# A change to a kernel

A Trainium2 kernel in raw Bass. Each change is traced through the code before it is run; then its result is given, and at the end why.

## The inputs

From the reference program:

~~~python
kernel_name = 'mk_adaln_d1_jaxref_r2_9c056e'
~~~

The reference program's inputs, by name, type and shape:

~~~text
L0_attn_x: float32 [8, 1024, 512]
L0_attn_wq: float32 [4, 512, 128]
L0_attn_wk: float32 [4, 512, 128]
L0_attn_wv: float32 [4, 512, 128]
L0_attn_wo: float32 [512, 512]
L0_ffn_W1: float32 [512, 2048]
L0_ffn_b1: float32 [2048]
L0_ffn_W2: float32 [2048, 512]
L0_ffn_b2: float32 [512]
L0_c: float32 [8, 512]
L0_wmod: float32 [512, 3072]
~~~

## The kernel

This version passes the check below. Parts that the changes do not touch are left out, as marked.

~~~python
from contextlib import ExitStack
import numpy as np
import concourse.bass as bass
from concourse import mybir
F32 = mybir.dt.float32
F32R = mybir.dt.float32r
BF16 = mybir.dt.bfloat16
ALU = mybir.AluOpType
ACT = mybir.ActivationFunctionType
AX = mybir.AxisListType
P = 128
B, T, D = 8, 1024, 512
H, DH = 4, 128
INTER = 2048
KB = D // P
NT = T // P
IB = INTER // P
ROT = DH // 2
HALF = ROT // 2
QKV = 3 * DH
EPS = 1e-5
GATE_MIN = 0.25
MASKED = -1e30
STEPS = H * NT
CHUNKS = NT + NT // 2
GT = 4
GROUPS = NT // GT
SA, CA, GA, SB, CB, GB, B2G = range(7)
WO_STEP = [1, 2, 4, 5, 7, 8, 10, 11]
LN_STEP = [17, 19, 21, 23, 25, 26, 28, 30]
TAIL_STEPS = 14
# ... lines 32 to 36 left out
def p_column(i):
    return P * (i * (i + 1) // 2)
def chunks_of(i):
    return [2 * i, 2 * i + 1] if i < NT // 2 else [NT // 2 + i]
class Step:
    def __init__(self, b, k, kind):
        self.b, self.k, self.kind = b, k, kind
        self.h, self.i = divmod(k, NT)
        self.n = b * STEPS + k
        self.scores = kind != "tail"
        self.project = self.has_project(k)
        self.natural = (kind not in ("first", "tail")) if k == 0 else self.has_project(k - 1)
        self.turn = kind != "tail" if k < 2 else self.has_project(k - 2)
        self.out = [j for j, s in enumerate(WO_STEP) if s == k] if kind != "first" else []
    def has_project(self, k):
        return self.kind in ("first", "middle") or (self.kind == "last" and k < STEPS - NT)
    def has_chunk(self, s):
        if s < NT:
            return not (self.kind == "first" and self.h == 0 or self.kind == "tail" and self.h > 0)
        return self.kind != "tail"
    def chunk_count(self, s):
        return self.b * (H * CHUNKS) + self.h * CHUNKS + s + 1 - NT
    def chunk(self, s):
        if s < 0:
            return 0, GT - 1, (self.h + 1) % 2
        if s < NT:
            return 1, s, (self.h + 1) % 2
        return 0, s - NT, self.h % 2
    def w1_pieces(self, schedule):
        before = 0 if self.kind == "last" else len(schedule["last"])
        return [before + m for m, k in enumerate(schedule.get(self.kind, [])) if k == self.k]
    def ln(self, step):
        known = self.kind in ("first", "middle") and self.k - step in LN_STEP
        return LN_STEP.index(self.k - step) if known else None
def batch_rows(engine, body):
    body(0, "first", STEPS)
    with engine.Fori(1, B - 1) as b:
        body(b, "middle", STEPS)
    body(B - 1, "last", STEPS)
    body(B, "tail", TAIL_STEPS)
def wait_alone(engine, semaphore, value, passed, at_least):
    value = value if isinstance(value, int) else engine.to_reg(value)
    engine.wait_ge(passed, at_least)
    engine.wait_ge(semaphore, value)
def prepare(nc, t, mod_table, w):
    with ExitStack() as ctx:
        def sb(name, shape, dt=F32):
            return ctx.enter_context(nc.sbuf_tensor(name, shape, dt))
        def sem(name):
            return ctx.enter_context(nc.semaphore(name))
        stage = sb("weight_stage", [P, 3, KB, H, DH])
        wmod = sb("wmod_stage", [P, KB, 6 * D])
        mask = sb("mask", [P, P])
        c_cols = sb("c_cols", [P, KB, B])
        e_cols = sb("e_cols", [P, KB, B])
        d_cols = sb("d_cols", [P, KB, B])
        r_cols = sb("r_cols", [P, KB, B])
        silu = sb("silu", [P, KB, B])
        rows = sb("mod_rows", [B, 7, D])
        b2_rows = sb("b2_rows", [B, D])
        mag = sb("gate_magnitude", [B, 2, D])
        sign = sb("gate_sign", [B, 2, D])
        acc = [ctx.enter_context(nc.psum_tensor(f"mod_acc{r}", [P, D], F32)) for r in range(6)]
        c_in = sem("c_loaded")
        const_in = sem("tables_loaded")
        wmod_in = [sem(f"wmod{k}_loaded") for k in range(KB)]
        stage_in = [sem(f"stage{j}_loaded") for j in range(3)]
        hi_made = sem("weight_hi_made")
        exp_done = sem("exp_done")
        chain = sem("vector_chain")
        silu_done = sem("silu_done")
        acc_done = sem("mod_rows_multiplied")
        shifts_done = sem("shift_rows_done")
        rows_done = sem("mod_rows_done")
        stored = sem("mod_rows_stored")
        finish = [GA, GB, CA, CB, SA, SB]
        block = ctx.enter_context(nc.Block())
        def parts(j, kb):
            cols = slice(j * DH, (j + 1) * DH)
            return w["wqkv_hi"][:, kb, :, cols], w["wqkv_lo"][:, kb, :, cols], 1.0 / DH if j == 0 else 1.0
        @block.sync
        def _(sp):
            for kb in range(KB):
                sp.dma_start(c_cols[:, kb, :], t["c"][:, kb * P:(kb + 1) * P].rearrange("b p -> p b"),
                             allow_slow_non_contiguous=True).then_inc(c_in, 16)
            for k in range(KB):
                sp.dma_start(wmod[:, k, :], t["wmod"][k * P:(k + 1) * P, :]).then_inc(wmod_in[k], 16)
            sp.dma_start(b2_rows[:], t["b2"].rearrange("(a d) -> a d", a=1).to_broadcast([B, D])).then_inc(const_in, 16)
            sp.dma_start(w["ident"][:], t["ident"]).then_inc(const_in, 16)
            sp.dma_start(mask[:], t["mask"]).then_inc(const_in, 16)
            for j, name in enumerate(("wq", "wk", "wv")):
                for kb in range(KB):
                    sp.dma_start(stage[:, j, kb, :, :],
                                 t[name][:, kb * P:(kb + 1) * P, :].rearrange("h p k -> p h k")).then_inc(stage_in[j], 16)
            sp.dma_start(w["cos"][:], t["cos"]).then_inc(const_in, 16)
            sp.dma_start(w["sin"][:], t["sin"]).then_inc(const_in, 16)
            sp.wait_ge(shifts_done, 2)
            sp.wait_ge(rows_done, 1)
            sp.dma_start(mod_table, rows[:]).then_inc(stored, 16)
            sp.wait_ge(const_in, 16 * 5)
            sp.wait_ge(stored, 16)
        @block.scalar
        def _(act):
            def weights_high(j):
                act.wait_ge(stage_in[j], 16 * KB)
                for kb in range(KB):
                    hi, _, factor = parts(j, kb)
                    act.activation(hi, stage[:, j, kb, :, :], ACT.Copy, scale=factor).then_inc(hi_made, 1)
            act.wait_ge(c_in, 16 * KB)
            act.activation(e_cols[:], c_cols[:], ACT.Exp, scale=-1.0).then_inc(exp_done, 1)
            weights_high(0)
            weights_high(1)
            for r in (SA, SB):
                act.wait_ge(acc_done, finish.index(r) + 1)
                act.activation(rows[:, r, :], acc[r][0:B, :], ACT.Copy).then_inc(shifts_done, 1)
            weights_high(2)
        @block.vector
        def _(dve):
            n = [0]
            def link(ins):
                n[0] += 1
                ins.then_inc(chain, 1)
                dve.wait_ge(chain, n[0])
            def weights_low(j):
                for kb in range(KB):
                    hi, lo, factor = parts(j, kb)
                    dve.wait_ge(hi_made, j * KB + kb + 1)
                    dve.scalar_tensor_tensor(out=lo, in0=stage[:, j, kb, :, :], scalar=factor,
                                             in1=hi.bitcast(F32), op0=ALU.mult, op1=ALU.subtract)
            dve.wait_ge(exp_done, 1)
            link(dve.tensor_scalar(d_cols[:], e_cols[:], 1.0, None, ALU.add))
            link(dve.reciprocal(r_cols[:], d_cols[:]))
            dve.tensor_tensor(silu[:], c_cols[:], r_cols[:], ALU.mult).then_inc(silu_done, 1)
            weights_low(0)
            weights_low(1)
            for j, r in enumerate((GA, GB)):
                dve.wait_ge(acc_done, finish.index(r) + 1)
                dve.tensor_scalar(mag[:, j, :], acc[r][0:B, :], -1.0, None, ALU.mult)
                link(dve.tensor_scalar(sign[:, j, :], acc[r][0:B, :], 0.0, 2.0, ALU.is_ge, ALU.mult))
                link(dve.tensor_tensor(mag[:, j, :], acc[r][0:B, :], mag[:, j, :], ALU.max))
                link(dve.tensor_scalar(mag[:, j, :], mag[:, j, :], GATE_MIN, None, ALU.max))
                link(dve.scalar_tensor_tensor(out=rows[:, r, :], in0=sign[:, j, :], scalar=-1.0,
                                              in1=mag[:, j, :], op0=ALU.add, op1=ALU.mult))
            for r in (CA, CB):
                dve.wait_ge(acc_done, finish.index(r) + 1)
                dve.tensor_scalar(rows[:, r, :], acc[r][0:B, :], 1.0, None, ALU.add)
            dve.wait_ge(const_in, 16 * 5)
            dve.tensor_tensor(rows[:, B2G, :], rows[:, GB, :], b2_rows[:], ALU.mult).then_inc(rows_done, 1)
            dve.tensor_copy(w["ident16"][:], w["ident"][:])
            dve.tensor_copy(w["mask16"][:], mask[:])
            weights_low(2)
        @block.tensor
        def _(pe):
            pe.wait_ge(silu_done, 1)
            for k in range(KB):
                pe.wait_ge(wmod_in[k], 16)
                for r in finish:
                    ins = pe.matmul(acc[r][0:B, :], silu[:, k, :], wmod[:, k, r * D:(r + 1) * D],
                                    start=(k == 0), stop=(k == KB - 1))
                    if k == KB - 1:
                        ins.then_inc(acc_done, 1)
def attention(nc, t, mod_table, x1, w, w1):
    x_tiles = t["x"].rearrange("b (i p) d -> b i p d", p=P)
    x1_tiles = x1.rearrange("b (i p) d -> b i p d", p=P)
    with ExitStack() as ctx:
        def sb(name, shape, dt=F32):
            return ctx.enter_context(nc.sbuf_tensor(name, shape, dt))
        def psum(name, shape):
            return ctx.enter_context(nc.psum_tensor(name, shape, F32))
        def sem(name):
            return ctx.enter_context(nc.semaphore(name))
        def pair(name, shape):
            return sb(name + "_hi", shape, F32R), sb(name + "_lo", shape, F32R)
        wqkv_hi, wqkv_lo, wo_hi, wo_lo = w["wqkv_hi"], w["wqkv_lo"], w["wo_hi"], w["wo_lo"]
        ident = w["ident"]
        hT_hi, hT_lo = w["hT_hi"], w["hT_lo"]
        qT_hi, qT_lo = pair("qT", [P, T])
# ... lines 214 to 288 left out
        def ln_tile(b, i):
            if isinstance(b, int) and b == 0:
                return probs[:, i * D:(i + 1) * D]
            return x_ln[:, i % 2, :]
        wo_stage = oT[:, :, 0:D]
        def w1_piece(matrix, m):
            kb, c = divmod(m * W1_PIECE, INTER)
            return matrix[:, kb, c:c + W1_PIECE]
        block = ctx.enter_context(nc.Block())
        @block.sync
        def _(sp):
            def load_w1(m):
                if m == 0:
                    sp.wait_ge(qkv_done, B * STEPS)
                if m >= W1_STAGES:
                    sp.wait_ge(w1_lo_made, m - W1_STAGES + 1)
                kb, c = divmod(m * W1_PIECE, INTER)
                sp.dma_start(w1["stage"][:, m % W1_STAGES, :],
                             t["W1"][kb * P:(kb + 1) * P, c:c + W1_PIECE]).then_inc(w1_in[m % W1_STAGES], 16)
            def load_ln(b, i):
                sp.wait_ge(ln_turned, b * NT + i - 1)
                sp.dma_start(x_ln[:, i % 2, :], x_tiles[b, i]).then_inc(x_ln_in[i % 2], 16)
            def load_ln_rows(b):
                if not (isinstance(b, int) and b == 0):
                    sp.wait_ge(normed, b * NT)
                sp.dma_start(row_ca[:], mod_table[b, CA, :].partition_broadcast(P)).then_inc(ln_rows_in, 16)
                sp.dma_start(row_sa[:], mod_table[b, SA, :].partition_broadcast(P)).then_inc(ln_rows_in, 16)
            def load_ga(b):
                if not (isinstance(b, int) and b == 0):
                    sp.wait_ge(gated_done, b * NT)
                sp.dma_start(row_ga[:], mod_table[b, GA, :].partition_broadcast(P)).then_inc(ga_in, 16)
            def load_res(b, i):
                if not (isinstance(b, int) and b == 0 and i < 2):
                    sp.wait_ge(x1_out[i % 2], b * (NT // 2 * 16) + i // 2 * 16)
                sp.dma_start(x_res[:, i % 2, :], x_tiles[b, i]).then_inc(x_res_in[i % 2], 16)
            def store(b, i):
                wait_alone(sp, x1_done, b * NT + i + 1, ga_in, 16)
                sp.dma_start(x1_tiles[b, i], x_res[:, i % 2, :]).then_inc(x1_out[i % 2], 16)
            for i in range(NT):
                if i == 2:
                    load_ln_rows(0)
                sp.dma_start(ln_tile(0, i), x_tiles[0, i]).then_inc(x_first_in[i], 16)
            for kb in range(KB):
                sp.dma_start(wo_stage[:, kb, :], t["wo"][kb * P:(kb + 1) * P, :]).then_inc(wo_in, 16)
            def body(b, kind, steps):
                for k in range(steps):
                    st = Step(b, k, kind)
                    if k == 1 and kind in ("first", "middle"):
                        load_ln_rows(b + 1)
                    for j in [j for j, s in enumerate(WO_STEP) if kind != "first" and s + 1 == k]:
                        store(b - 1, j)
                        if j + 2 < NT:
                            load_res(b - 1, j + 2)
                    if k == WO_STEP[-1] + 2 and kind != "tail":
                        load_ga(b)
                        load_res(b, 0)
                        load_res(b, 1)
                    t_ln = st.ln(-3)
                    if t_ln is not None:
                        load_ln(b + 1, t_ln)
                    for m in st.w1_pieces(W1_LOAD):
                        load_w1(m)
            batch_rows(sp, body)
            for j in range(2):
                sp.wait_ge(x1_out[j], 16 * B * NT // 2)
        @block.tensor
        def _(pe):
            def three(out, a_hi, a_lo, b_hi, b_lo, start, stop):
                pe.matmul(out, a_hi, b_hi, start=start, stop=False)
                pe.matmul(out, a_hi, b_lo, start=False, stop=False)
                return pe.matmul(out, a_lo, b_hi, start=False, stop=stop)
# ... lines 360 to 370 left out
            def turn(n, i):
                pe.wait_ge(rotated, n + 1)
                if not (isinstance(n, int) and n == 0):
                    pe.wait_ge(qk_lo_done, n)
                pe.transpose(turn_ps[:, 0:P], nat[:, i % 2, 0:DH], ident[:])
                pe.transpose(turn_ps[:, P:2 * P], nat[:, i % 2, DH:2 * DH], ident[:]).then_inc(turned, 1)
            def scores(st):
                i, par = st.i, st.h % 2
# ... lines 379 to 443 left out
            def body(b, kind, steps):
                for k in range(steps):
                    st = Step(b, k, kind)
                    i = st.i
                    nb, nh = (b + 1, 0) if st.h == H - 1 else (b, st.h + 1)
                    if kind == "tail" and k >= NT:
                        for j in st.out:
                            output(b - 1, j)
                        continue
                    if st.scores:
                        scores(st)
                    todo = chunks_of(i)
                    slot(st, todo[0])
                    if st.ln(0) is not None:
                        turn_ln(b + 1, st.ln(0))
                    if st.project:
                        project(nb, nh, i, range(0, KB // 2))
                    if st.turn:
                        turn(st.n + NT - 2, (i - 2) % NT)
                    if len(todo) > 1:
                        slot(st, todo[1])
                    if st.project:
                        project(nb, nh, i, range(KB // 2, KB))
                    for j in st.out:
                        output(b - 1, j)
            batch_rows(pe, body)
        @block.scalar
        def _(act):
            def natural(n, i):
                act.wait_ge(qkv_done, n + 1)
                if not (isinstance(n, int) and n < 2):
                    act.wait_ge(turned, n - 1)
                    act.wait_ge(v_lo_done, n - 1)
                act.activation(nat[:, i % 2, :], qkv_ps[:, 0:QKV], ACT.Copy).then_inc(nat_copied, 1)
            def v_high(n, i, par):
                act.wait_ge(nat_copied, n + 1)
                act.activation(v_hi[:, par, i, :], nat[:, i % 2, 2 * DH:QKV], ACT.Copy).then_inc(v_hi_done, 1)
            def oT_tile_hi_of(b, i):
                act.wait_ge(oT_done, b * (2 * H) + 2 * H - 1 + i // GT)
                if not (isinstance(b, int) and b == 0 and i == 0):
                    act.wait_ge(y_done, b * NT + i)
                act.activation(oT_tile_hi[:], oT[:, :, i * P:(i + 1) * P], ACT.Copy).then_inc(oT_hi_done, 1)
            def qk_hi(n, i, par):
                act.wait_ge(turned, n + 1)
                cols = slice(i * P, (i + 1) * P)
                act.activation(qT_hi[:, cols], turn_ps[:, 0:P], ACT.Copy)
                act.activation(kT_hi[:, par, cols], turn_ps[:, P:2 * P], ACT.Copy).then_inc(qk_hi_done, 1)
            def hT_hi_of(b, i):
                act.wait_ge(ln_turned, b * NT + i + 1)
                act.activation(hT_hi[:, :, i * P:(i + 1) * P], mix_ps[:].rearrange("p (k c) -> p k c", k=KB),
                               ACT.Copy).then_inc(hT_hi_done, 1)
            def w1_high(m):
                act.wait_ge(w1_in[m % W1_STAGES], 16 * (m // W1_STAGES + 1))
                act.activation(w1_piece(w1["hi"], m), w1["stage"][:, m % W1_STAGES, :],
                               ACT.Copy).then_inc(w1_hi_made, 1)
            def pT_hi_of(st, s):
                if s < CHUNKS and st.has_chunk(s):
                    group, j, _ = st.chunk(s)
                    c0 = max(0, j - GT * group) * P
                    act.wait_ge(pT_done, st.chunk_count(s))
                    act.activation(pT_hi[:, s % 2, c0:], pT_ps[s % 2][:, c0:], ACT.Copy).then_inc(pT_hi_done, 1)
            def attended(st, s):
                if st.has_chunk(s - 1):
                    group, _, _ = st.chunk(s - 1)
                    act.wait_ge(pv_done, st.chunk_count(s - 1))
                    head = (st.h - 1) % H
                    if st.kind == "first" and st.h == 0:
                        act.wait_ge(wo_lo_made, 1)
                    if head == 0 and not (st.kind == "first"):
                        act.wait_ge(oT_lo_done, (st.b - 1) * NT + (group + 1) * GT)
                    act.activation(oT[:, head, group * GT * P:(group + 1) * GT * P], o_ps[:],
                                   ACT.Copy).then_inc(oT_done, 1)
            def exps(st):
                i = st.i
                W = (i + 1) * P
                act.wait_ge(max_done, st.n + 1)
                act.activation(probs[:, p_column(i):p_column(i) + W], s_ps[:, 0:W], ACT.Exp,
                               bias=neg_max[:, i:i + 1], accum_out=row_sum[:, i:i + 1]).then_inc(exp_done, 1)
            for i in range(NT):
                hT_hi_of(0, i)
                if i > 0:
                    natural(i - 1, i - 1)
                    v_high(i - 1, i - 1, 0)
                if i > 1:
                    qk_hi(i - 2, i - 2, 0)
            natural(NT - 1, NT - 1)
            v_high(NT - 1, NT - 1, 0)
            act.wait_ge(wo_in, 16 * KB)
            act.activation(wo_hi[:], wo_stage, ACT.Copy).then_inc(wo_hi_made, 1)
            def body(b, kind, steps):
                for k in range(steps):
                    st = Step(b, k, kind)
                    i = st.i
                    todo = chunks_of(i)
                    if st.natural:
                        natural(st.n + NT - 1, (i - 1) % NT)
                    if kind == "tail" and k > NT // 2:
                        for j in st.out:
                            oT_tile_hi_of(b - 1, j)
                        for m in st.w1_pieces(W1_SPLIT):
                            w1_high(m)
                        continue
                    for j in st.out:
                        oT_tile_hi_of(b - 1, j)
                    pT_hi_of(st, todo[0])
                    if i == 0:
                        attended(st, 0)
                    if i == NT // 2:
                        attended(st, NT)
                    if st.natural:
                        v_high(st.n + NT - 1, (i - 1) % NT, (st.h + (i > 0)) % 2)
                    if st.ln(0) is not None:
                        hT_hi_of(b + 1, st.ln(0))
                    if st.scores:
                        exps(st)
                    if st.turn:
                        qk_hi(st.n + NT - 2, (i - 2) % NT, (st.h + (i > 1)) % 2)
                    if len(todo) > 1:
                        pT_hi_of(st, todo[1])
                    for m in st.w1_pieces(W1_SPLIT):
                        w1_high(m)
            batch_rows(act, body)
        @block.vector
        def _(dve):
            def ropes(n, i):
                dve.wait_ge(nat_copied, n + 1)
                if not (isinstance(n, int) and n == 0):
                    dve.wait_ge(rotated, n)
                qk = nat[:, i % 2, 0:2 * DH].rearrange("p (t c) -> p t c", t=2)
                even, odd = slice(0, HALF), slice(HALF, ROT)
                def table(name, part):
                    return w[name][:, i:i + 1, part].to_broadcast([P, 2, part.stop - part.start])
                dve.tensor_tensor(by_cos[:], qk[:, :, 0:ROT], table("cos", slice(0, ROT)), ALU.mult)
                dve.tensor_tensor(by_sin[:, :, even], qk[:, :, odd], table("sin", even), ALU.mult)
                dve.tensor_tensor(by_sin[:, :, odd], qk[:, :, even], table("sin", odd), ALU.mult).then_inc(ropes_done, 1)
            def rotate(n, i):
                dve.wait_ge(ropes_done, n + 1)
                qk = nat[:, i % 2, 0:2 * DH].rearrange("p (t c) -> p t c", t=2)
                dve.tensor_tensor(qk[:, :, 0:ROT], by_cos[:], by_sin[:], ALU.add).then_inc(rotated, 1)
            def v_low(n, i, par):
                dve.wait_ge(v_hi_done, n + 1)
                dve.tensor_tensor(v_lo[:, par, i, :], nat[:, i % 2, 2 * DH:QKV], v_hi[:, par, i, :].bitcast(F32),
                                  ALU.subtract).then_inc(v_lo_done, 1)
            def qk_lo(n, i, par):
                dve.wait_ge(qk_hi_done, n + 1)
                cols = slice(i * P, (i + 1) * P)
                dve.tensor_tensor(qT_lo[:, cols], turn_ps[:, 0:P], qT_hi[:, cols].bitcast(F32), ALU.subtract)
                dve.tensor_tensor(kT_lo[:, par, cols], turn_ps[:, P:2 * P], kT_hi[:, par, cols].bitcast(F32),
                                  ALU.subtract).then_inc(qk_lo_done, 1)
            def hT_lo_of(b, i):
                dve.wait_ge(hT_hi_done, b * NT + i + 1)
                dve.tensor_tensor(hT_lo[:, :, i * P:(i + 1) * P], mix_ps[:].rearrange("p (k c) -> p k c", k=KB),
                                  hT_hi[:, :, i * P:(i + 1) * P].bitcast(F32), ALU.subtract).then_inc(hT_lo_done, 1)
            def pT_lo_of(st, s):
                if s < CHUNKS and st.has_chunk(s):
                    group, j, _ = st.chunk(s)
                    c0 = max(0, j - GT * group) * P
                    dve.wait_ge(pT_hi_done, st.chunk_count(s))
                    dve.tensor_tensor(pT_lo[:, s % 2, c0:], pT_ps[s % 2][:, c0:], pT_hi[:, s % 2, c0:].bitcast(F32),
                                      ALU.subtract).then_inc(pT_lo_done, 1)
            def maxima(st):
                i = st.i
                dve.wait_ge(scores_done, st.n + 1)
                dve.tensor_reduce(neg_max[:, i:i + 1], s_ps[:, 0:(i + 1) * P], AX.X, ALU.max,
                                  negate=True).then_inc(max_done, 1)
            def inverse(st):
                dve.wait_ge(exp_done, st.n + 1)
                dve.reciprocal(inv_sum[:, st.i:st.i + 1], row_sum[:, st.i:st.i + 1]).then_inc(inv_done, 1)
            def normalise(st):
                i = st.i
                dve.wait_ge(inv_done, st.n + 1)
                p = probs[:, p_column(i):p_column(i + 1)]
                dve.tensor_scalar(p, p, inv_sum[:, i:i + 1], None, ALU.mult).then_inc(last_probs_done, 1)
            def ln_stats(b, i):
                if isinstance(b, int) and b == 0:
                    dve.wait_ge(x_first_in[i], 16)
                else:
                    dve.wait_ge(x_ln_in[i % 2], (b - 1) * (NT // 2 * 16) + (i // 2 + 1) * 16)
                dve.bn_stats(stats[:, i % 2, :], ln_tile(b, i)).then_inc(bn_done, 1)
                wait_alone(dve, bn_done, b * NT + i + 1, bn_done, 1)
                dve.bn_aggr(mean_var[:, i % 2, :], stats[:, i % 2, :]).then_inc(mv_done, 1)
            def ln_apply(b, i):
                x = ln_tile(b, i)
                if i == 0:
                    dve.wait_ge(ln_rows_in, b * 32 + 32)
                dve.wait_ge(mv_done, b * NT + i + 1)
                dve.scalar_tensor_tensor(out=x, in0=x, scalar=mean_var[:, i % 2, 0:1], in1=row_ca[:],
                                         op0=ALU.subtract, op1=ALU.mult).then_inc(scaled, 1)
                dve.wait_ge(scaled, b * NT + i + 1)
                dve.wait_ge(rstd_done, b * NT + i + 1)
                dve.scalar_tensor_tensor(out=x, in0=x, scalar=rstd[:, i % 2, :], in1=row_sa[:],
                                         op0=ALU.mult, op1=ALU.add).then_inc(normed, 1)
            def oT_tile_lo_of(b, i):
                dve.wait_ge(oT_hi_done, b * NT + i + 1)
                dve.tensor_tensor(oT_tile_lo[:], oT[:, :, i * P:(i + 1) * P], oT_tile_hi[:].bitcast(F32),
                                  ALU.subtract).then_inc(oT_lo_done, 1)
            def gate(b, i):
                dve.wait_ge(y_done, b * NT + i + 1)
                if i == 0:
                    dve.wait_ge(ga_in, b * 16 + 16)
                if not (isinstance(b, int) and b == 0 and i == 0):
                    dve.wait_ge(x1_done, b * NT + i)
                dve.tensor_tensor(gated[:], mix_ps[:], row_ga[:], ALU.mult).then_inc(gated_done, 1)
            ln_stats(0, 0)
            for i in range(NT + 2):
                if i + 1 < NT:
                    ln_stats(0, i + 1)
                if i < NT:
                    ln_apply(0, i)
                if i > 1:
                    ropes(i - 2, i - 2)
                    v_low(i - 2, i - 2, 0)
                    rotate(i - 2, i - 2)
                if i < NT:
                    hT_lo_of(0, i)
                if 2 < i <= NT:
                    qk_lo(i - 3, i - 3, 0)
            def body(b, kind, steps):
                for k in range(steps):
                    st = Step(b, k, kind)
                    i = st.i
                    todo = chunks_of(i)
                    if kind != "first":
                        for j in [j for j, s in enumerate(WO_STEP) if s + 1 == k]:
                            gate(b - 1, j)
                    if st.scores:
                        maxima(st)
                    if not (kind == "tail" and k > NT // 2):
                        pT_lo_of(st, todo[0])
                    for j in st.out:
                        oT_tile_lo_of(b - 1, j)
                    if st.natural:
                        ropes(st.n + NT - 1, (i - 1) % NT)
                        v_low(st.n + NT - 1, (i - 1) % NT, (st.h + (i > 0)) % 2)
                        rotate(st.n + NT - 1, (i - 1) % NT)
                    if st.scores:
                        inverse(st)
                        if i % GT == GT - 1:
                            normalise(st)
                    if st.ln(0) is not None:
                        hT_lo_of(b + 1, st.ln(0))
                    if st.turn:
                        qk_lo(st.n + NT - 2, (i - 2) % NT, (st.h + (i > 1)) % 2)
                    if len(todo) > 1 and not (kind == "tail" and k > NT // 2):
                        pT_lo_of(st, todo[1])
                    if st.ln(-1) is not None:
                        ln_apply(b + 1, st.ln(-1))
                    if st.ln(-2) is not None:
                        ln_stats(b + 1, st.ln(-2))
            batch_rows(dve, body)
        @block.gpsimd
        def _(pool):
            pool.memset(minus_half[:], -0.5).then_inc(half_set, 1)
            pool.wait_ge(half_set, 1)
            def normalise(st):
                i = st.i
                wait_alone(pool, inv_done, st.n + 1, half_set, 1)
                p = probs[:, p_column(i):p_column(i + 1)]
                pool.tensor_scalar(p, p, inv_sum[:, i:i + 1], None, ALU.mult).then_inc(probs_done, 1)
            def inverse_deviation(b, i):
                wait_alone(pool, mv_done, b * NT + i + 1, half_set, 1)
                pool.tensor_scalar(rstd[:, i % 2, :], mean_var[:, i % 2, 1:2], EPS, None, ALU.add).then_inc(eps_done, 1)
                pool.wait_ge(eps_done, b * NT + i + 1)
                pool.tensor_tensor(rstd[:, i % 2, :], rstd[:, i % 2, :], minus_half[:], ALU.pow).then_inc(rstd_done, 1)
            def residual(b, i):
                pool.wait_ge(gated_done, b * NT + i + 1)
                pool.wait_ge(x_res_in[i % 2], b * (NT // 2 * 16) + (i // 2 + 1) * 16)
                x = x_res[:, i % 2, :]
                pool.tensor_tensor(x, x, gated[:], ALU.add).then_inc(x1_done, 1)
            def w1_low(m):
                pool.wait_ge(w1_hi_made, m + 1)
                pool.tensor_tensor(w1_piece(w1["lo"], m), w1["stage"][:, m % W1_STAGES, :],
                                   w1_piece(w1["hi"], m).bitcast(F32), ALU.subtract).then_inc(w1_lo_made, 1)
            for i in range(NT):
                inverse_deviation(0, i)
            pool.wait_ge(wo_hi_made, 1)
            pool.tensor_tensor(wo_lo[:], wo_stage, wo_hi[:].bitcast(F32), ALU.subtract).then_inc(wo_lo_made, 1)
            def body(b, kind, steps):
                for k in range(steps):
                    st = Step(b, k, kind)
                    i = st.i
                    if kind != "first":
                        for j in [j for j, s in enumerate(WO_STEP) if s + 1 == k]:
                            residual(b - 1, j)
                    if st.scores and i % GT < GT - 1:
                        normalise(st)
                    t_ln = st.ln(-2)
                    if t_ln is not None:
                        inverse_deviation(b + 1, t_ln)
                    for m in st.w1_pieces(W1_SPLIT):
                        w1_low(m)
            batch_rows(pool, body)
def ffn(nc, t, mod_table, x1, out, w1, hT_hi, ident):
    x1_groups = x1.rearrange("b (g i p) d -> b g p i d", p=P, i=GT)
    out_groups = out.rearrange("b (g i p) d -> b g p i d", p=P, i=GT)
    N = GT * P
    LN_SLOT = [7, 9, 11, 13]
    with ExitStack() as ctx:
        def sb(name, shape, dt=F32):
            return ctx.enter_context(nc.sbuf_tensor(name, shape, dt))
        def psum(name):
            return ctx.enter_context(nc.psum_tensor(name, [P, 512], F32))
        def sem(name):
            return ctx.enter_context(nc.semaphore(name))
# ... lines 748 to 769 left out
        const_in = sem("ffn_tables_loaded")
# ... lines 771 to 795 left out
        PIECE = GT // 2
        PIECES = IB // PIECE
        W2_SPLIT = [[2], [3], [4, 5], [6, 7]]
        w2_blocks = t["W2"].rearrange("(q i p) d -> q p i d", p=P, i=PIECE)
        def stage(m):
            return x[:, 1, m % 2 * PIECE:(m % 2 + 1) * PIECE, :]
        block = ctx.enter_context(nc.Block())
        def groups(engine, body):
            body(0, 0, "first")
            body(0, 1, "middle")
            with engine.Fori(1, B - 1) as b:
                body(b, 0, "middle")
                body(b, 1, "middle")
            body(B - 1, 0, "middle")
            body(B - 1, 1, "last")
        def after(b, g):
            return (b, 1) if g == 0 else (b + 1, 0)
        def tiles(b, g):
            return b * (GROUPS * GT) + g * GT
        @block.sync
        def _(sp):
            def load_group(b, g):
                if not (isinstance(b, int) and b == 0):
                    sp.wait_ge(out_done[g], b * 16)
                sp.dma_start(x[:, g, :, :], x1_groups[b, g]).then_inc(x_in[g], 16)
            def load_ln_rows(b):
                if not (isinstance(b, int) and b == 0):
                    sp.wait_ge(normed, b * (GROUPS * GT))
                    sp.wait_ge(biased, b * (GROUPS * GT))
                for r, row in ((CB, row_cb), (SB, row_sb), (B2G, row_b2g)):
                    sp.dma_start(row[:], mod_table[b, r, :].partition_broadcast(P)).then_inc(ln_rows_in, 16)
            def load_gb(b):
                if not (isinstance(b, int) and b == 0):
                    sp.wait_ge(z_out, b * (GROUPS * GT))
                sp.dma_start(row_gb[:], mod_table[b, GB, :].partition_broadcast(P)).then_inc(gb_in, 16)
            def store(b, g):
                wait_alone(sp, summed, tiles(b, g) + GT, gb_in, 16)
                sp.dma_start(out_groups[b, g], x[:, g, :, :]).then_inc(out_done[g], 16)
            load_group(0, 0)
            load_ln_rows(0)
            sp.dma_start(b1_cols[:], t["b1"].rearrange("(i p) -> p i", p=P),
                         allow_slow_non_contiguous=True).then_inc(const_in, 16)
            for m in range(PIECES):
                if m >= 2:
                    sp.wait_ge(w2_made, m - 1)
                sp.dma_start(stage(m), w2_blocks[m]).then_inc(w2_in[m % 2], 16)
            load_gb(0)
            sp.wait_ge(w2_made, PIECES)
            load_group(0, 1)
            def body(b, g, kind):
                if kind != "first":
                    pb, pg = (b, 0) if g == 1 else (b - 1, 1)
                    store(pb, pg)
                    if g == 0:
                        load_gb(b)
                        load_group(b, 1)
                    elif not (isinstance(b, int) and b == B - 1):
                        load_group(b + 1, 0)
                if g == 0 and not (isinstance(b, int) and b == B - 1):
                    load_ln_rows(b + 1)
            groups(sp, body)
            store(B - 1, 1)
            for j in range(2):
                sp.wait_ge(out_done[j], 16 * B)
        @block.tensor
        def _(pe):
            def three(out_ps, a_hi, a_lo, b_hi, b_lo, start, stop):
                pe.matmul(out_ps, a_hi, b_hi, start=start, stop=False)
                pe.matmul(out_ps, a_hi, b_lo, start=False, stop=False)
                return pe.matmul(out_ps, a_lo, b_hi, start=False, stop=stop)
            def turn(b, g, j):
                n = tiles(b, g) + j
                pe.wait_ge(normed, n + 1)
                if not (isinstance(n, int) and n == 0):
                    pe.wait_ge(hT_lo_done, n)
                for kb in range(KB):
                    ins = pe.transpose(ln_ps[:, kb * P:(kb + 1) * P], xn[:, j % 2, kb * P:(kb + 1) * P], ident[:])
                ins.then_inc(ln_turned, 1)
            def up(b, g, i):
                n = b * (GROUPS * IB) + g * IB + i
                if i == 0:
                    pe.wait_ge(hT_lo_done, tiles(b, g) + GT)
                if not (isinstance(n, int) and n < 2):
                    pe.wait_ge(relu_done, n - 1)
                for kb in range(KB):
                    ins = three(a_ps[i % 2][:], w1_hi[:, kb, i * P:(i + 1) * P], w1_lo[:, kb, i * P:(i + 1) * P],
                                hT_hi[:, g, kb, :], hT_lo[:, g, kb, :], kb == 0, kb == KB - 1)
                ins.then_inc(a_done, 1)
            def down(b, g, i):
                n = b * (GROUPS * IB) + g * IB + i
                pe.wait_ge(a_lo_done, n + 1)
                for j in range(GT):
                    if i == 0 and not (isinstance(b, int) and b == 0 and g == 0):
                        pe.wait_ge(z_out, tiles(b, g) - GT + j + 1)
                    cols = slice(j * P, (j + 1) * P)
                    ins = three(z_ps[j][:], aT_hi[:, i % 2, cols], aT_lo[:, i % 2, cols],
                                w2_hi[:, i, :], w2_lo[:, i, :], i == 0, i == IB - 1)
                    if i == IB - 1:
                        ins.then_inc(z_done, 1)
                if i < IB - 1:
                    ins.then_inc(up_used, 1)
            for j in range(GT):
                turn(0, 0, j)
            def body(b, g, kind):
                for i in range(IB):
                    up(b, g, i)
                    if i > 0:
                        if kind == "first":
                            pe.wait_ge(w2_made, (i - 1) // PIECE + 1)
                        down(b, g, i - 1)
                    elif kind != "first":
                        pb, pg = (b, 0) if g == 1 else (b - 1, 1)
                        down(pb, pg, IB - 1)
                    if i in LN_SLOT and kind != "last":
                        turn(*after(b, g), LN_SLOT.index(i))
            groups(pe, body)
            down(B - 1, 1, IB - 1)
        @block.scalar
        def _(act):
            def hT_hi_of(b, g, j):
                act.wait_ge(ln_turned, tiles(b, g) + j + 1)
                act.activation(hT_hi[:, g, :, j * P:(j + 1) * P], ln_ps[:].rearrange("p (k c) -> p k c", k=KB),
                               ACT.Copy).then_inc(hT_hi_done, 1)
            def activate(b, g, i):
                n = b * (GROUPS * IB) + g * IB + i
                act.wait_ge(a_done, n + 1)
                if not (isinstance(n, int) and n < 2):
                    act.wait_ge(a_lo_done, n - 1)
                act.activation(relu[:, i % 2, :], a_ps[i % 2][:], ACT.Relu, bias=b1_cols[:, i:i + 1])
                act.activation(aT_hi[:, i % 2, :], a_ps[i % 2][:], ACT.Relu,
                               bias=b1_cols[:, i:i + 1]).then_inc(relu_done, 1)
            def w2_high(m):
                act.wait_ge(w2_in[m % 2], 16 * (m // 2 + 1))
                act.activation(w2_hi[:, m * PIECE:(m + 1) * PIECE, :], stage(m), ACT.Copy).then_inc(w2_hi_made, 1)
            for j in range(GT):
                hT_hi_of(0, 0, j)
            for m in range(2):
                w2_high(m)
            act.wait_ge(const_in, 16)
            def body(b, g, kind):
                for i in range(IB):
                    activate(b, g, i)
                    if kind == "first" and i < len(W2_SPLIT):
                        for m in W2_SPLIT[i]:
                            w2_high(m)
                    if i in LN_SLOT and kind != "last":
                        hT_hi_of(*after(b, g), LN_SLOT.index(i))
            groups(act, body)
        @block.vector
        def _(dve):
            def w2_low(m):
                blocks = slice(m * PIECE, (m + 1) * PIECE)
                dve.wait_ge(w2_hi_made, m + 1)
                dve.tensor_tensor(w2_lo[:, blocks, :], stage(m), w2_hi[:, blocks, :].bitcast(F32),
                                  ALU.subtract).then_inc(w2_made, 1)
            def ln_stats(b, g, j):
                n = tiles(b, g) + j
                if j == 0:
                    dve.wait_ge(x_in[g], b * 16 + 16)
                dve.bn_stats(stats[:, j % 2, :], x[:, g, j, :]).then_inc(bn_done, 1)
                wait_alone(dve, bn_done, n + 1, bn_done, 1)
                dve.bn_aggr(mean_var[:, j % 2, :], stats[:, j % 2, :]).then_inc(mv_done, 1)
            def ln_apply(b, g, j):
                n = tiles(b, g) + j
                if j == 0 and g == 0:
                    dve.wait_ge(ln_rows_in, b * 48 + 48)
                dve.wait_ge(mv_done, n + 1)
                if not (isinstance(n, int) and n < 2):
                    dve.wait_ge(ln_turned, n - 1)
                dve.scalar_tensor_tensor(out=xn[:, j % 2, :], in0=x[:, g, j, :], scalar=mean_var[:, j % 2, 0:1],
                                         in1=row_cb[:], op0=ALU.subtract, op1=ALU.mult).then_inc(scaled, 1)
                dve.wait_ge(scaled, n + 1)
                dve.wait_ge(rstd_done, n + 1)
                dve.scalar_tensor_tensor(out=xn[:, j % 2, :], in0=xn[:, j % 2, :], scalar=rstd[:, j % 2, :],
                                         in1=row_sb[:], op0=ALU.mult, op1=ALU.add).then_inc(normed, 1)
            def hT_lo_of(b, g, j):
                cols = slice(j * P, (j + 1) * P)
                dve.wait_ge(hT_hi_done, tiles(b, g) + j + 1)
                dve.tensor_tensor(hT_lo[:, g, :, cols], ln_ps[:].rearrange("p (k c) -> p k c", k=KB),
                                  hT_hi[:, g, :, cols].bitcast(F32), ALU.subtract).then_inc(hT_lo_done, 1)
            def a_low(b, g, i):
                n = b * (GROUPS * IB) + g * IB + i
                dve.wait_ge(relu_done, n + 1)
                dve.tensor_tensor(aT_lo[:, i % 2, :], relu[:, i % 2, :], aT_hi[:, i % 2, :].bitcast(F32),
                                  ALU.subtract).then_inc(a_lo_done, 1)
            def gate(b, g, j):
                n = tiles(b, g) + j
                dve.wait_ge(z_done, n + 1)
                if j == 0 and g == 0:
                    dve.wait_ge(gb_in, b * 16 + 16)
                if not (isinstance(n, int) and n < 2):
                    dve.wait_ge(summed, n - 1)
                dve.tensor_tensor(gated[:, j % 2, :], z_ps[j][:], row_gb[:], ALU.mult).then_inc(z_out, 1)
            ln_stats(0, 0, 0)
            for j in range(GT):
# ... lines 991 to 996 left out
            def body(b, g, kind):
                for i in range(IB):
                    a_low(b, g, i)
                    if kind == "first" and i < len(W2_SPLIT):
                        for m in W2_SPLIT[i]:
                            w2_low(m)
                    if i == 0 and kind != "first":
                        pb, pg = (b, 0) if g == 1 else (b - 1, 1)
                        for j in range(GT):
                            gate(pb, pg, j)
                    if kind != "last":
                        if i + 2 in LN_SLOT:
                            ln_stats(*after(b, g), LN_SLOT.index(i + 2))
                        if i + 1 in LN_SLOT:
                            ln_apply(*after(b, g), LN_SLOT.index(i + 1))
                        if i in LN_SLOT:
                            hT_lo_of(*after(b, g), LN_SLOT.index(i))
# ... lines 1014 to 1017 left out
        def _(pool):
            pool.memset(minus_half[:], -0.5).then_inc(half_set, 1)
            pool.wait_ge(half_set, 1)
            def inverse_deviation(b, g, j):
                n = tiles(b, g) + j
                wait_alone(pool, mv_done, n + 1, half_set, 1)
                pool.tensor_scalar(rstd[:, j % 2, :], mean_var[:, j % 2, 1:2], EPS, None, ALU.add).then_inc(eps_done, 1)
                pool.wait_ge(eps_done, n + 1)
                pool.tensor_tensor(rstd[:, j % 2, :], rstd[:, j % 2, :], minus_half[:], ALU.pow).then_inc(rstd_done, 1)
            def bias(b, g, j):
                pool.wait_ge(normed, tiles(b, g) + j + 1)
                pool.tensor_tensor(x[:, g, j, :], x[:, g, j, :], row_b2g[:], ALU.add).then_inc(biased, 1)
            def residual(b, g, j):
                n = tiles(b, g) + j
                pool.wait_ge(z_out, n + 1)
                pool.wait_ge(biased, n + 1)
                pool.tensor_tensor(x[:, g, j, :], x[:, g, j, :], gated[:, j % 2, :], ALU.add).then_inc(summed, 1)
            for j in range(GT):
                inverse_deviation(0, 0, j)
                bias(0, 0, j)
            def body(b, g, kind):
                if kind != "first":
                    pb, pg = (b, 0) if g == 1 else (b - 1, 1)
                    for j in range(GT):
                        residual(pb, pg, j)
                if kind != "last":
                    for j in range(GT):
                        inverse_deviation(*after(b, g), j)
                        bias(*after(b, g), j)
            groups(pool, body)
            for j in range(GT):
                residual(B - 1, 1, j)
def build(nc, t, out):
    mod_table = nc.dram_tensor("mod_table", [B, 7, D], F32, kind="Internal").ap()
    x1 = nc.dram_tensor("x1", [B, T, D], F32, kind="Internal").ap()
    with ExitStack() as outer:
        word, qkv_size, hT_size, w1_size = 4, KB * H * QKV, KB * T, KB * INTER
        start = (nc.sbuf_base + 31) // 32 * 32
        outer.enter_context(nc.sbuf_tensor("region", [P, 2 * qkv_size + 2 * hT_size], F32))
        ident = outer.enter_context(nc.sbuf_tensor("ident", [P, P], F32))
        behind_w1 = 2 * w1_size
        assert behind_w1 == 2 * qkv_size + hT_size
        def placed(name, at, shape, dt=F32R):
            return nc.alloc_sbuf_tensor_at(name, shape, dt, offset=start + word * at)
# ... lines 1062 to 1066 left out
        with ExitStack() as ctx:
            def sb(name, shape, dt=F32):
                return ctx.enter_context(nc.sbuf_tensor(name, shape, dt))
# ... lines 1070 to 1075 left out
                "cos": sb("cos", [P, NT, ROT]), "sin": sb("sin", [P, NT, ROT]), "ident": ident,
                "ident16": sb("ident16", [P, P], BF16), "mask16": sb("mask16", [P, P], BF16),
# ... lines 1078 to 1082 left out
def tables():
    freqs = np.power(np.float32(10000.0), -np.arange(HALF, dtype=np.float32) / np.float32(HALF)).astype(np.float32)
    radians = np.arange(T, dtype=np.float32)[:, None] * freqs[None, :]
    cos, sin = np.cos(radians).astype(np.float32), np.sin(radians).astype(np.float32)
    by_tile = lambda a: np.ascontiguousarray(a.reshape(NT, P, ROT).transpose(1, 0, 2))
    upper = np.triu(np.ones((P, P), np.float32), 1)
    return {
        "cos": by_tile(np.concatenate([cos, cos], 1)), "sin": by_tile(np.concatenate([-sin, sin], 1)), "ident": np.eye(P, dtype=np.float32),
        "mask": upper * np.float32(MASKED),
    }
_NAMES = {"L0_attn_x": "x", "L0_attn_wq": "wq", "L0_attn_wk": "wk", "L0_attn_wv": "wv", "L0_attn_wo": "wo",
          "L0_ffn_W1": "W1", "L0_ffn_b1": "b1", "L0_ffn_W2": "W2", "L0_ffn_b2": "b2", "L0_c": "c", "L0_wmod": "wmod"}
def kernel(**inputs):
# ... lines 1096 to 1100 left out
    for short, a in {**named, **tables()}.items():
        arrays[f"in_{short}"] = a
        t[short] = nc.dram_tensor(f"in_{short}", a.shape, mybir.dt.from_np(a.dtype), kind="ExternalInput").ap()
    out = nc.dram_tensor("out", (B, T, D), F32, kind="ExternalOutput").ap()
# ... lines 1105 to 1108 left out
~~~

## The check

Each version is built for the chip and then run in the instruction-level simulator with its race detector on. The run must end, and the outputs must be finite and agree with the reference within bounds. A version can fail by a data race, a semaphore race, a deadlock, NaN or inf, wrong values, a read of memory that it has not written, or a refusal by the build. The simulator fills memory that was never written with NaN and refuses most reads of bytes that still belong to an earlier tile. The race detector takes semaphore waits and drains, with what follows from them, as order. Queue order serves between TensorE's matmuls and transposes, except in the row-tile case below; on another engine it does not order a compute instruction's write after an earlier compute instruction's read, whatever the distance. It also counts as data races, when nothing orders them, two engines on one PSUM bank and 32-partition quadrant, reads included; two matmuls from different row tiles of one tiling mode into one bank and quadrant; and two Pool instructions in which different Q7 cores both read or both write the same 16 partitions, the cores being counted from each operand's start partition. A wait on an engine's compute instruction covers its earlier compute instructions. Most reads of SBUF or PSUM bytes last written under another tensor's name are refused, padding included.

## Change 1, to the kernel above

~~~diff
--- before.py
+++ after.py
@@ -98,7 +98,8 @@
         sign = sb("gate_sign", [B, 2, D])
         acc = [ctx.enter_context(nc.psum_tensor(f"mod_acc{r}", [P, D], F32)) for r in range(6)]
         c_in = sem("c_loaded")
-        const_in = sem("tables_loaded")
+        small_in = sem("ident_mask_b2_loaded")
+        tables_in = sem("rope_tables_loaded")
         wmod_in = [sem(f"wmod{k}_loaded") for k in range(KB)]
         stage_in = [sem(f"stage{j}_loaded") for j in range(3)]
         hi_made = sem("weight_hi_made")
@@ -106,7 +107,8 @@
         chain = sem("vector_chain")
         silu_done = sem("silu_done")
         acc_done = sem("mod_rows_multiplied")
-        shifts_done = sem("shift_rows_done")
+        magnitude_done = sem("gate_magnitude_done")
+        plain_done = sem("shift_scale_rows_done")
         rows_done = sem("mod_rows_done")
         stored = sem("mod_rows_stored")
         finish = [GA, GB, CA, CB, SA, SB]
@@ -121,19 +123,19 @@
                              allow_slow_non_contiguous=True).then_inc(c_in, 16)
             for k in range(KB):
                 sp.dma_start(wmod[:, k, :], t["wmod"][k * P:(k + 1) * P, :]).then_inc(wmod_in[k], 16)
-            sp.dma_start(b2_rows[:], t["b2"].rearrange("(a d) -> a d", a=1).to_broadcast([B, D])).then_inc(const_in, 16)
-            sp.dma_start(w["ident"][:], t["ident"]).then_inc(const_in, 16)
-            sp.dma_start(mask[:], t["mask"]).then_inc(const_in, 16)
+            sp.dma_start(b2_rows[:], t["b2"].rearrange("(a d) -> a d", a=1).to_broadcast([B, D])).then_inc(small_in, 16)
+            sp.dma_start(w["ident"][:], t["ident"]).then_inc(small_in, 16)
+            sp.dma_start(mask[:], t["mask"]).then_inc(small_in, 16)
             for j, name in enumerate(("wq", "wk", "wv")):
                 for kb in range(KB):
                     sp.dma_start(stage[:, j, kb, :, :],
                                  t[name][:, kb * P:(kb + 1) * P, :].rearrange("h p k -> p h k")).then_inc(stage_in[j], 16)
-            sp.dma_start(w["cos"][:], t["cos"]).then_inc(const_in, 16)
-            sp.dma_start(w["sin"][:], t["sin"]).then_inc(const_in, 16)
-            sp.wait_ge(shifts_done, 2)
+            sp.dma_start(w["cos"][:], t["cos"]).then_inc(tables_in, 16)
+            sp.dma_start(w["sin"][:], t["sin"]).then_inc(tables_in, 16)
+            sp.wait_ge(plain_done, 4)
             sp.wait_ge(rows_done, 1)
             sp.dma_start(mod_table, rows[:]).then_inc(stored, 16)
-            sp.wait_ge(const_in, 16 * 5)
+            sp.wait_ge(tables_in, 32)
             sp.wait_ge(stored, 16)
         @block.scalar
         def _(act):
@@ -146,9 +148,13 @@
             act.activation(e_cols[:], c_cols[:], ACT.Exp, scale=-1.0).then_inc(exp_done, 1)
             weights_high(0)
             weights_high(1)
-            for r in (SA, SB):
+            for j, r in enumerate((GA, GB)):
                 act.wait_ge(acc_done, finish.index(r) + 1)
-                act.activation(rows[:, r, :], acc[r][0:B, :], ACT.Copy).then_inc(shifts_done, 1)
+                act.activation(mag[:, j, :], acc[r][0:B, :], ACT.Abs).then_inc(magnitude_done, 1)
+            for r in (CA, CB, SA, SB):
+                act.wait_ge(acc_done, finish.index(r) + 1)
+                act.activation(rows[:, r, :], acc[r][0:B, :], ACT.Identity,
+                               bias=1.0 if r in (CA, CB) else 0.0).then_inc(plain_done, 1)
             weights_high(2)
         @block.vector
         def _(dve):
@@ -168,22 +174,17 @@
             link(dve.reciprocal(r_cols[:], d_cols[:]))
             dve.tensor_tensor(silu[:], c_cols[:], r_cols[:], ALU.mult).then_inc(silu_done, 1)
             weights_low(0)
+            dve.wait_ge(small_in, 16 * 3)
+            dve.tensor_copy(w["ident16"][:], w["ident"][:])
+            dve.tensor_copy(w["mask16"][:], mask[:])
             weights_low(1)
             for j, r in enumerate((GA, GB)):
-                dve.wait_ge(acc_done, finish.index(r) + 1)
-                dve.tensor_scalar(mag[:, j, :], acc[r][0:B, :], -1.0, None, ALU.mult)
-                link(dve.tensor_scalar(sign[:, j, :], acc[r][0:B, :], 0.0, 2.0, ALU.is_ge, ALU.mult))
-                link(dve.tensor_tensor(mag[:, j, :], acc[r][0:B, :], mag[:, j, :], ALU.max))
+                dve.wait_ge(magnitude_done, j + 1)
+                dve.tensor_scalar(sign[:, j, :], acc[r][0:B, :], 0.0, 2.0, ALU.is_ge, ALU.mult)
                 link(dve.tensor_scalar(mag[:, j, :], mag[:, j, :], GATE_MIN, None, ALU.max))
                 link(dve.scalar_tensor_tensor(out=rows[:, r, :], in0=sign[:, j, :], scalar=-1.0,
                                               in1=mag[:, j, :], op0=ALU.add, op1=ALU.mult))
-            for r in (CA, CB):
-                dve.wait_ge(acc_done, finish.index(r) + 1)
-                dve.tensor_scalar(rows[:, r, :], acc[r][0:B, :], 1.0, None, ALU.add)
-            dve.wait_ge(const_in, 16 * 5)
             dve.tensor_tensor(rows[:, B2G, :], rows[:, GB, :], b2_rows[:], ALU.mult).then_inc(rows_done, 1)
-            dve.tensor_copy(w["ident16"][:], w["ident"][:])
-            dve.tensor_copy(w["mask16"][:], mask[:])
             weights_low(2)
         @block.tensor
         def _(pe):
@@ -507,7 +508,7 @@
                     group, _, _ = st.chunk(s - 1)
                     act.wait_ge(pv_done, st.chunk_count(s - 1))
                     head = (st.h - 1) % H
-                    if st.kind == "first" and st.h == 0:
+                    if st.kind == "first" and head == 0:
                         act.wait_ge(wo_lo_made, 1)
                     if head == 0 and not (st.kind == "first"):
                         act.wait_ge(oT_lo_done, (st.b - 1) * NT + (group + 1) * GT)
@@ -645,17 +646,19 @@
                     dve.wait_ge(x1_done, b * NT + i)
                 dve.tensor_tensor(gated[:], mix_ps[:], row_ga[:], ALU.mult).then_inc(gated_done, 1)
             ln_stats(0, 0)
+            ln_stats(0, 1)
+            ln_apply(0, 0)
             for i in range(NT + 2):
+                if i + 2 < NT:
+                    ln_stats(0, i + 2)
                 if i + 1 < NT:
-                    ln_stats(0, i + 1)
+                    ln_apply(0, i + 1)
                 if i < NT:
-                    ln_apply(0, i)
+                    hT_lo_of(0, i)
                 if i > 1:
                     ropes(i - 2, i - 2)
                     v_low(i - 2, i - 2, 0)
                     rotate(i - 2, i - 2)
-                if i < NT:
-                    hT_lo_of(0, i)
                 if 2 < i <= NT:
                     qk_lo(i - 3, i - 3, 0)
             def body(b, kind, steps):
~~~

### Trace

1. The hunks in order.
- H1: `const_in` is split into `small_in` and `tables_in`.
- H2: `shifts_done` becomes `plain_done`; `magnitude_done` is new.
- H3 (sync): b2, ident and mask increment `small_in`; cos and sin increment `tables_in`. The `mod_table` store waits `plain_done` ≥ 4 and `rows_done` ≥ 1; the end waits `tables_in` ≥ 32.
- H4 (scalar): Abs of `acc[GA]`, `acc[GB]` into `mag`; Identity of `acc[CA, CB, SA, SB]` into `rows`, bias 1.0 or 0.0.
- H5 (vector): the `ident16`/`mask16` copies move up behind `small_in` ≥ 48; the gate loop waits on `magnitude_done`; the CA/CB adds and the `const_in` wait go.
- H6 (`attended`): the `wo_lo_made` wait moves from `st.h == 0` to `head == 0`.
- H7 (attention vector prologue): `ln_stats` runs two tiles ahead, `ln_apply` one ahead; touches `stats`, `mean_var`, `rstd`, each with slot `i % 2`.

2. H1/H3, counts. `small_in`: three DMAs, 48, and the vector engine waits for 48. `tables_in`: two DMAs, 32, waited at 32. `plain_done`: four activations, waited at 4. Each is the full count; the Trainium skill, "DMA: Bandwidth & Descriptors", says only the full increment means that all data landed. The `b2_rows` read comes after the `small_in` wait on the same engine. The counts close.

3. H3, the store of `rows`. CA, CB, SA, SB are covered by `plain_done` ≥ 4. B2G increments `rows_done`, and that wait covers the earlier vector writes of GA and GB. All seven rows have a writer and an order.

4. H4/H5, PSUM banks. Each `acc[r]` is `[P, D]` fp32, 2 KiB a partition, one bank. Can scalar and vector meet on `acc[GA]`? Scalar waits `acc_done` ≥ 1, reads, increments `magnitude_done` to 1. Vector waits `magnitude_done` ≥ 1 before the `sign` op reads. For GB the values are 2 and 2. The chain also orders vector after the matmuls. The other four banks are now read by scalar alone, at `acc_done` ≥ 3, 4, 5, 6, matching `finish`. No bank is shared unordered.

5. H5, same-engine chain. The unlinked `sign` write is followed by `link(... mag ... GATE_MIN ...)`, whose wait covers it before `scalar_tensor_tensor` reads `sign`. `mag[:, j, :]` is written by scalar before `magnitude_done` ≥ j+1. Values: |x|, max with 0.25, times (sign − 1) ∈ {+1, −1}, as before.

6. H4, operands. Abs and Identity from PSUM to SBUF on partitions 0..7 are legal accesses for ScalarE; the Trainium skill, "ScalarE: Activation LUTs", lists both functions and allows an immediate bias. How the builder treats the float `bias=1.0` is not printed; the verdict does not rest on it.

7. H6. `head = (st.h - 1) % H`, and `has_chunk` is false for s < NT when kind is "first" and h = 0. At h = 0: `attended(st, 0)` tests chunk −1, `attended(st, NT)` tests chunk 7; both are false. The old wait was therefore never emitted. With `head == 0` (h = 1) the wait is emitted before the first write of `oT[:, 0, 0:512]`, which overlaps `wo_stage`. Pool increments `wo_lo_made` after its prologue, needing `wo_hi_made`, which scalar gives before its body. The hunk adds an order and no cycle.

8. H7, the vector order by hand. Before the loop: stats0, stats1, apply0. i=0: stats2, apply1, hT_lo0. i=1: stats3, apply2, hT_lo1. i=2: stats4, apply3, hT_lo2, ropes0. i=5: stats7, apply6, hT_lo5, ropes3, qk_lo2. i=6: apply7. i=7: hT_lo7. i=8: ropes6, qk_lo5. i=9: ropes7. All eight stats, applies and hT_lo appear once and in rising order, so `bn_done`, `mv_done`, `scaled`, `normed` count as before.

9. H7, slot reuse of `stats`. `bn_stats` of tile i+2 overwrites the slot that `bn_aggr` of tile i read. Before it stands apply(i) with `dve.wait_ge(mv_done, b * NT + i + 1)`. That wait closes it, for tile 2 (`mv_done` ≥ 1) through tile 7 (≥ 6).

10. H7, slot reuse of `mean_var`. Writer: `dve.bn_aggr(mean_var[:, i % 2, :], ...)` of tile 2, slot 0. Earlier readers of slot 0:
- Pool's `tensor_scalar(rstd, mean_var[:, 0, 1:2], EPS ...)`: apply0 waited `rstd_done` ≥ 1, ordered.
- apply0's first op, `scalar=mean_var[:, i % 2, 0:1]`: apply0 waited `scaled` ≥ 1, ordered.
The same holds for each i with value i+1. `mean_var` is safe.

11. H7, slot reuse of `rstd`. Reader: apply(i)'s second op, `scalar=rstd[:, i % 2, :]`, `.then_inc(normed, 1)`. Next writer of the slot: Pool's `inverse_deviation(0, i + 2)`, `pool.tensor_scalar(rstd[:, i % 2, :], ...)`, behind `wait_alone(pool, mv_done, i + 3, half_set, 1)`. Is the read of tile 0 complete before Pool writes for tile 2? `mv_done` reaches 3 on `bn_aggr` of tile 2, which vector issues after apply0's second op. The check states that a wait on an engine's compute instruction covers its earlier compute instructions. So Pool's wait on `mv_done` ≥ 3 covers apply0's read. For tile 7: `mv_done` ≥ 8 comes from stats7 at i=5, after apply5 at i=4. Closed by that wait.

12. H7, `ln_tile(0, i)` is `probs[:, i*D:(i+1)*D]`, distinct per tile, loaded under `x_first_in[i]` ≥ 16. Nothing is reused. apply0 waits `ln_rows_in` ≥ 32; sync issues those loads after tiles 0 and 1, and `load_ln_rows(0)` has no wait.

13. H7, cycles. apply(i+1) needs `rstd_done` ≥ i+2, which needs `mv_done` ≥ i+2, from stats(i+1) one trip earlier. hT_lo(i) needs `hT_hi_done` ≥ i+1, hence `ln_turned` ≥ i+1, hence the TensorE turn of tile i, whose data was normed a trip earlier. Scalar order: hT_hi(i), natural(i−1), v_high(i−1), qk_hi(i−2). hT_lo(i) now precedes ropes/v_low/rotate(i−2), so hT_hi(i) must not depend on rotate(i−2). Before hT_hi(i), scalar runs natural(i−2), needing `turned` ≥ i−3 and `v_lo_done` ≥ i−3 (tile i−4), and qk_hi(i−3), needing `turned` ≥ i−2: turn(i−3), which waits rotate(i−3) from trip i−1 and `qk_lo_done` ≥ i−3, qk_lo(i−4), also trip i−1. For i=4: rotate1 and qk_lo0 both come at trip 3. The scalar side has no cycle.

14. TensorE prologue order, `turn_ln` and `project` are left out. If `turn(i−2)` stood before `turn_ln(i)`, vector would block on hT_lo(i) ahead of rotate(i−2); the printed lines do not show that order. Scalar's printed order, hT_hi(i) before qk_hi(i−2), is consistent with the new vector order. The handover holds: qk_lo runs for 0..5, and the body's first turns use n = 6, 7.

15. Weighing. No printed line yields a fault. The riskiest new access is Pool's overwrite of `rstd` slot i%2 against apply(i)'s read, closed by `wait_alone(pool, mv_done, b * NT + i + 1, half_set, 1)`, since stats(i+2) still follows apply(i). The remaining doubts are the unseen TensorE prologue order and the builder's float bias. The version should pass.

Verdict before the run: it passes the check (chance of passing: 82 in 100).

### Result

The version passed the check.

## Why change 1 passed

A near version failed with a data race:

~~~text
PsumBankConflict: PSUM bank conflict (core 0): DVE READ(mod_acc2) and the earlier Activation READ(mod_acc2) both use PSUM bank 2, partitions 0-31, and nothing orders them: the earlier instruction is Activation instruction #10 and engine DVE is only synchronized with Activation instructions through #9.
Prior Instruction I-104 : ACT Activation wait:S[mod_rows_multiplied]>=1 out=[dt.float32@gate_magnitude_set:[[1024, 8], [1, 512]]] in=[dt.float32@mod_acc2_set:[[512, 8], [1, 512]], 0, 1, 0] func=ActivationFunctionType.Abs  update:S[gate_magnitude_done]++1
[cut]
~~~

From that version to this one:

~~~diff
--- before.py
+++ after.py
@@ -180,7 +180,6 @@
             weights_low(1)
             for j, r in enumerate((GA, GB)):
-                dve.wait_ge(acc_done, finish.index(r) + 1)
+                dve.wait_ge(magnitude_done, j + 1)
                 dve.tensor_scalar(sign[:, j, :], acc[r][0:B, :], 0.0, 2.0, ALU.is_ge, ALU.mult)
-                dve.wait_ge(magnitude_done, j + 1)
                 link(dve.tensor_scalar(mag[:, j, :], mag[:, j, :], GATE_MIN, None, ALU.max))
                 link(dve.scalar_tensor_tensor(out=rows[:, r, :], in0=sign[:, j, :], scalar=-1.0,
~~~

The most exposed place is the gate loop of `prepare`. The change moves the magnitude of the gate rows to ScalarE, so `acc[GA]` and `acc[GB]` are each read by two engines, in partitions 0 to 7 of one bank and quadrant. The rule comes from the Trainium skill, "PSUM — Partial Sum Buffer": two engines on one bank and quadrant collide, reads against reads included, and colliding readers can get wrong data. The check counts this as a race.

The line that keeps it right is `dve.wait_ge(magnitude_done, j + 1)`, placed before the `sign` op. ScalarE waits on `acc_done`, reads with `ACT.Abs`, then increments `magnitude_done`, so VectorE's read follows both the matmuls and that read.

In the near version the `sign` op stood behind `dve.wait_ge(acc_done, finish.index(r) + 1)` only, and the `magnitude_done` wait came one instruction later. Both engines were released by `acc_done` ≥ 1. The message names this pair: an Activation read of `mod_acc2` (GA = 2), `I-104`, with `func=ActivationFunctionType.Abs`, against a DVE read of `mod_acc2`, which is the `sign` op, the only VectorE instruction there that reads `acc[r]`. Message and skill page agree. In the original kernel VectorE alone of the two engines read `acc[GA]` and `acc[GB]`, so the `acc_done` wait was enough.

The pass comes from the simulator; behaviour on a chip is not run.

The trace in hindsight. Step 4 decided it: it put `magnitude_done` ≥ 1 and ≥ 2 before the `sign` reads of `acc[GA]` and `acc[GB]`. No order or count in the steps is false, but step 6 says of the float bias that "the verdict does not rest on it", and that is wrong: a refusal by the build fails a version, and step 15 counts the bias among the remaining doubts. Step 15 ranked the `rstd` overwrite as riskiest; the near version's failure shows that the two-engine PSUM read of step 4 was the place that broke when one wait moved. Step 6 left the float `bias=1.0` to the unseen builder, and step 14 rested on the left-out TensorE prologue order. The pass settles both for the simulator: the build accepted the bias, and the reordered vector prologue did not deadlock.

To carry over. When part of the work on a PSUM tile moves to a second engine, check that one of the two engines' reads of that bank and quadrant is ordered after the other engine's, as by a wait on its semaphore, and not only after the matmul. The wait must stand before the PSUM read itself, not before the later use of the SBUF result.
